# A change to a kernel

A Trainium2 kernel in raw Bass. Each change is traced through the code before it is run; then its result is given, and at the end why.

## The inputs

From the reference program:

~~~python
kernel_name = 'mk_gps_d1_gnn_r8_5834b6'
~~~

The reference program's inputs, by name, type and shape:

~~~text
x: float32 [6250, 256]
src: int32 [106250]
dst: int32 [106250]
L0_gnn_ln_w: float32 [256]
L0_gnn_ln_b: float32 [256]
L0_gnn_W1: float32 [256, 512]
L0_gnn_att_src1: float32 [8, 64]
L0_gnn_att_dst1: float32 [8, 64]
L0_gnn_b1: float32 [512]
L0_gnn_W2: float32 [512, 256]
L0_gnn_att_src2: float32 [1, 256]
L0_gnn_att_dst2: float32 [1, 256]
L0_gnn_b2: float32 [256]
L0_mix_t: float32 [4]
L0_mix_w_qkv: float32 [256, 384]
L0_mix_mem_kv: float32 [2, 4, 32, 4]
L0_mix_w_out: float32 [128, 256]
L0_mix_b_out: float32 [256]
L0_mix_g_out: float32 [256]
L0_mix_g_pre: float32 [256]
L0_ffn_gate_w: float32 [256, 8]
L0_ffn_gate_b: float32 [8]
L0_ffn_w1: float32 [8, 256, 1024]
L0_ffn_b1: float32 [8, 1024]
L0_ffn_w2: float32 [8, 1024, 256]
L0_ffn_b2: float32 [8, 256]
~~~

## The kernel

This version passes the check below. Parts that the changes do not touch are left out, as marked.

~~~python
from contextlib import ExitStack
import math
import concourse.bass as bass
from concourse import mybir
F32 = mybir.dt.float32
I32 = mybir.dt.int32
BF16 = mybir.dt.bfloat16
ALU = mybir.AluOpType
ACT = mybir.ActivationFunctionType
X = mybir.AxisListType.X
RMAX = bass.bass_isa.ReduceOp.max
IndexOn = bass.IndirectOffsetOnAxis
P = 128
# ... lines 14 to 22 left out
SLOTS = 2 * GROUPS + CROSS
# ... lines 24 to 47 left out
AT_W, AT_ID, AT_R, AT_NM = 2 * D, 2 * D + 1, 2 * D + 2, 2 * D + 3
# ... lines 49 to 100 left out
def paired(first, last):
    return first >= 0 and last < SLOTS // 4 and all(len(steps_of(n)) == 2 for n in range(first, last + 1))
# ... lines 103 to 106 left out
class Chain:
    def __init__(self, eng, sem):
        self.eng, self.sem, self.base, self.n = eng, sem, 0, 0
    def at(self, base):
        self.base, self.n = base, 0
    def link(self, ins):
        self.n += 1
        ins.then_inc(self.sem, 1)
        self.eng.wait_ge(self.sem, self.base + self.n)
    def closed(self, per_step):
        assert self.n == per_step, self.n
# ... lines 118 to 130 left out
def gps_program(nc, x, src, dst, ln_w, ln_b, W1, att_s1, att_d1, b1, W2, att_s2, att_d2, b2,
# ... lines 132 to 134 left out
    with root:
# ... lines 136 to 148 left out
            def sb(name, shape, dt=F32):
                return stack.enter_context(nc.sbuf_tensor(name, shape, dt))
            def sem(name):
                taken.append(nc.alloc_semaphore(name=name))
                return taken[-1]
            return sb, sem
        sb, sem = allocator(root)
        PS = root.enter_context(nc.psum_tensor("PS", [P, 8, 512], F32))
# ... lines 157 to 168 left out
        with ExitStack() as mid:
# ... lines 170 to 174 left out
            ADM = sb1("ADM1", [P, TILES, 2 * H1])
            SELF = sb1("SELF1", [P, TILES, H1])
            ACC = sb1("ACC1", [P, TILES, ROW1])
            dev.update(W2A=W2A, b1c=b1c, b1m=b1m, AD1=AD1)
            front(nc, allocator, dev, ACC)
            walk(nc, allocator, dev, LAYER1, table1, AD1, ADM, SELF, ACC)
            between(nc, allocator, dev, ACC, AD2)
# ... lines 182 to 186 left out
        dev.update(c1=c1, c2=c2, w1=w1, w2=w2)
        with ExitStack() as tokens:
# ... lines 189 to 193 left out
            with ExitStack() as mid:
                sb2, _ = allocator(mid)
                ADM = sb2("ADM2", [P, TILES, 2])
                SELF = sb2("SELF2", [P, TILES, 1])
                ACC = sb2("ACC2", [P, TILES, D + 1])
                walk2(nc, allocator, dev, table2, AD2, ADM, SELF, ACC, XR, weights[:, :])
# ... lines 200 to 202 left out
                XB = flat[:, 0:size].rearrange("p (u j n) -> p u j n", u=2, j=CT)
# ... lines 204 to 209 left out
def front(nc, allocator, dev, ACC):
    PS, ident, iota_row, ones, mean, rstd, unit, SRC, DST, TK, AD1 = (dev[k] for k in (
        "PS", "ident", "iota_row", "ones", "mean", "rstd", "unit", "SRC", "DST", "TK", "AD1"))
# ... lines 213 to 216 left out
    with ExitStack() as st:
        sb, sem = allocator(st)
# ... lines 219 to 245 left out
        own, fold_own, edge_own = sem("norm_own"), sem("fold_own"), sem("edge_own")
# ... lines 247 to 258 left out
        def _(sp):
# ... lines 260 to 263 left out
            for j, v in enumerate((dev["att_s1"], dev["att_d1"])):
# ... lines 265 to 273 left out
            for j, v in enumerate(("att_s2", "att_d2")):
# ... lines 275 to 315 left out
        def _(act):
# ... lines 317 to 326 left out
            def normal(t):
# ... lines 328 to 330 left out
                act.activation(Y[:, t % 4, :], xt[:, t, :], ACT.Identity, bias=nmr[:, t:t + 1], scale=rstd[:, t:t + 1]).then_inc(y_ready, 1)
            def copy(t):
# ... lines 333 to 335 left out
                for k in range(2):
                    last = act.activation(YT[:, t % 4, k, :], PS[:, 4 + t % 2, k * P:(k + 1) * P], ACT.Identity, bias=lb[:, k:k + 1], scale=lw[:, k:k + 1])
# ... lines 338 to 357 left out
        def _(pe):
# ... lines 359 to 375 left out
            def edges(k):
                if k > 1:
                    pe.wait_ge(edge_copied, k - 1)
                for j, part in enumerate((SF[:, k, 0:P], SF[:, k, P:GROUP], DF[:, k, 0:P], DF[:, k, P:GROUP])):
                    last = pe.transpose(PS[:, 6 + k % 2, j * PG:(j + 1) * PG], part, ident[0:PG, 0:PG])
                last.then_inc(edge_turned, 1)
            def across():
                pe.wait_ge(edge_copied, KT)
                for j, part in enumerate((SFV, DFV)):
# ... lines 385 to 412 left out
        def _(dve):
            own_, fold_, edge_ = Chain(dve, own), Chain(dve, fold_own), Chain(dve, edge_own)
# ... lines 415 to 422 left out
            def spread(p):
                a, b = FROM[p], FROM[p + 1]
                me, mo, ve, vo = (bn[:, a:b, c] for c in (1, 4, 2, 5))
                own_.link(dve.tensor_tensor(ta[:, a:b], me, mo, ALU.subtract))
# ... lines 427 to 437 left out
            def attention(k, then=lambda: None):
# ... lines 439 to 441 left out
                for j in range(2):
                    fold_.link(dve.tensor_tensor(prod[:, :].rearrange("p (a b) -> p a b", a=2), cols[:, :, 0:256],
                                                 att[:, j, :].rearrange("p (a b) -> p a b", a=2), ALU.mult))
                    fold_.link(dve.tensor_reduce(WA[:, k, ROW1 + 8 * j:ROW1 + 8 * j + 8],
                                                 prod[:, :].rearrange("p (h c) -> p h c", c=C1), X, ALU.add))
# ... lines 447 to 476 left out
            def edges_to_float(k):
# ... lines 478 to 484 left out
                edge_.link(dve.tensor_scalar(DF[:, k, :], DF[:, k, :], first_f[:, k:k + 1], None, ALU.subtract))
                dve.tensor_copy(D16[:, k, :], DF[:, k, :]).then_inc(rows_narrow, 1)
                if k == KT - 1:
# ... lines 488 to 490 left out
                    edge_.link(dve.tensor_scalar(DFV[:, :], DFV[:, :], first_v[:, :], None, ALU.subtract))
# ... lines 492 to 508 left out
            def second(k, j):
# ... lines 510 to 514 left out
                own_.link(dve.tensor_reduce(W2A[:, k, at:at + 1], prod[:, 0:D], X, ALU.add))
# ... lines 516 to 524 left out
            def extremes(j, a, b):
                dve.wait_ge(rows_ready, b)
                by_head = AD1[:, a:b, 0:H1].rearrange("p t h -> p h t")
                dve.tensor_reduce(ext[:, j, 0:H1], by_head, X, ALU.max)
                return dve.tensor_reduce(ext[:, j, H1:], by_head, X, ALU.min, negate=True)
# ... lines 530 to 569 left out
            ext_ = Chain(dve, ext_own)
            ext_.link(extremes(1, TILES - 4, TILES))
            dve.tensor_tensor(ext[:, 0, :], ext[:, 0, :], ext[:, 1, :], ALU.max).then_inc(ext_ready, 1)
            dve.wait_ge(ext_turned, 1)
            dve.tensor_reduce(extc[:, :], PS[0:2 * H1, 6, 0:P], X, ALU.max).then_inc(ext_most, 1)
def rounds(t, u, ring=2):
    return 16 * ((t - u) // ring) + 16 if isinstance(t, int) else (t - u) * (16 // ring) + 16
def rounds4(t, u):
    return (t - u) * 4 + 16
class Layer:
    def __init__(self, heads, row, wide, banks, logit_cols):
        self.heads = heads
        self.row = row
        self.wide = wide
        self.banks = banks
        self.logit_cols = logit_cols
LAYER1 = Layer(H1, ROW1, ROW1, 2, [256 + a * HALF + j for a in range(2) for j in range(4)])
LAYER2 = Layer(1, ROW2, D + 1, 1, [0])
def walk(nc, allocator, dev, layer, table, AD, ADM, SELF, ACC, arena=None):
    PS, ident, iota_row, ones, SRC, DST, TK = (dev[k] for k in (
        "PS", "ident", "iota_row", "ones", "SRC", "DST", "TK"))
    rows16, lanes = dev["rows16"], dev["lanes"]
    H, W = layer.heads, layer.wide
    tag = f"w{H}_"
    B = 4
    NB = SLOTS // B
    RING = 6
    CHUNK = 3
    assert SLOTS % B == 0
    with ExitStack() as st:
        sb, sem = allocator(st)
        place = sb if arena is None else carver(arena)
        G = place(tag + "G", [P, RING, B, layer.row])
        S = place(tag + "S", [P, RING, B, P])
        DR = sb(tag + "DR", [P, 2, CHUNK, B * P], BF16)
        ST = sb(tag + "ST", [P, 3, B, P], BF16)
        parts = sb(tag + "parts", [P, TILES, 3, 2 * H], BF16)
        node = sb(tag + "node", [P, 2, B, 2 * H])
        rest = sb(tag + "rest", [P, TILES, 2 * H])
        Z = sb(tag + "Z", [P, 2, B, H])
        PW = sb(tag + "PW", [P, RING, B, H])
        SW = None if H > 1 else place(tag + "SW", [P, 2, B, P])
        fetched = [sem(f"{tag}fetched{r}") for r in range(RING)]
        hot = sem(tag + "hot")
        row_in, st_ready = [sem(f"{tag}row_in{u}") for u in range(2)], sem(tag + "st_ready")
        spread = sem(tag + "spread")
        z_ready, weighed = sem(tag + "z_ready"), sem(tag + "weighed")
        scaled = sem(tag + "scaled")
        summed = sem(tag + "summed")
        merged = sem(tag + "merged")
        own = sem(tag + "logit_own")
        split, parts_ready = sem(tag + "split"), sem(tag + "parts_ready")
        act_scaled, raised = sem(tag + "act_scaled"), sem(tag + "raised")
        blank = None if H > 1 else place(tag + "blank", [P, ROWX])
        blank_ready, cleared = sem(tag + "blank_ready"), sem(tag + "cleared")
        exta = sb("x" + tag + "exta", [P, 2 * H])
        MX = sb("x" + tag + "MX", [P, TILES, H])
# ... lines 627 to 632 stand in the diff
        XG = place("x" + tag + "Gx", [P, layer.row])
        xidx = sb("x" + tag + "idx", [P, 1], I32)
        XS = place("x" + tag + "Sx", [P, P])
        off = sb("x" + tag + "off", [P, P])
        diag = S[:, 4:6, :, :].rearrange("p r b q -> p (r b) q")
        self_ready, own_scaled = sem(tag + "self_ready"), sem(tag + "own_scaled")
        mxs = sb("x" + tag + "mxs", [P, H])
        xreleased = sem("x" + tag + "x_released")
        xstaged, xfetched, xused = sem("x" + tag + "x_staged"), sem("x" + tag + "x_fetched"), sem("x" + tag + "x_used")
        cols, spread_out, xown = sem("x" + tag + "x_cols"), sem("x" + tag + "x_ps"), sem("x" + tag + "x_own")
        assert H > 1
        block = st.enter_context(nc.Block())
        def weights_of(r):
            return PS[:, 6 + r % 2, 6 * B * H:7 * B * H].rearrange("p (b c) -> p b c", b=B)
        def filled(q):
            return q * (16 * B) + 16 * B
        def tiles_of(kind, n):
            steps = steps_of(n)
            _, values = nc.values_load_multi_w_load_instructions(
                TK[0:1, steps[0][0]:steps[-1][0] + 1], engines=[kind], min_val=0, max_val=TILES - 1,
                skip_runtime_bounds_check_because="a tile is a row's number over 128, below the count of tiles")
            return values
        @block.sync
        def _(sp):
            for c in range(-(-NB // CHUNK)):
                if c > 1:
                    sp.wait_ge(st_ready, (c - 1) * CHUNK)
                w = min(CHUNK, NB - c * CHUNK)
                sp.dma_start(DR[:, c % 2, 0:w, :].rearrange("p n e -> p (n e)"),
                             rows16[c * CHUNK * B:(c * CHUNK + w) * B, :].rearrange("b e -> (b e)").partition_broadcast(P)).then_inc(row_in[c % 2], 16)
        @block.gpsimd
        def _(pool):
            def fetch(n, r, before=None):
                if before is not None:
                    pool.wait_ge(summed, sums_after(before))
                for b in range(B):
                    pool.indirect_dma_start(G[:, r, b, :], None, table, IndexOn(ap=SRC[:, n * B + b:n * B + b + 1], axis=0)).then_inc(fetched[r], 16)
            fetch(0, 0)
            for n in range(1, RING):
                fetch(n, n)
            pool.wait_ge(flag_ready, 1)
            with pool.If(pool.value_load(wide[0:1, 0:1], min_val=0, max_val=1) > 0):
                for s, _ in tiles(pool, 0, SLOTS, 1):
                    pool.wait_ge(xused, s + 1)
                    pool.wait_ge(xstaged, s + 1)
                    pool.sem_inc(xreleased, 1)
                    pool.indirect_dma_start(XG[:, :], None, table, IndexOn(ap=xidx[:, 0:1], axis=0)).then_inc(xfetched, 16)
            for n in range(NB - RING):
                fetch(n + RING, n % RING, At(None, RING, n))
        @block.scalar
        def _(act):
            def weigh(n, r):
                act.wait_ge(z_ready, n + 1)
                if H == 8:
                    act.activation(weights_of(r), Z[:, r % 2, :, :], ACT.Exp).then_inc(raised, 1)
                    out = G[:, r, :, :].rearrange("p b (a c) -> p b a c", a=2)[:, :, :, 4 * C1:]
                    act.activation(out, Z[:, r % 2, :, :].rearrange("p b (a c) -> p b a c", a=2), ACT.Exp).then_inc(weighed, 1)
                else:
                    act.activation(PW[:, r, :, :], Z[:, r % 2, :, :], ACT.Exp).then_inc(weighed, 1)
            def scale_last(n, r):
                if H == 8:
                    act.wait_ge(weighed, n + 1)
                    for h in range(H):
                        at, w = h // 4 * HALF + h % 4 * C1, h // 4 * HALF + 4 * C1 + h % 4
                        feat = G[:, r, B - 1, at:at + C1]
                        last = act.activation(feat, feat, ACT.Copy, scale=G[:, r, B - 1, w:w + 1])
                    last.then_inc(act_scaled, 1)
            def scale_own(t):
                for h in range(H):
                    at = h // 4 * HALF + h % 4 * C1
                    last = act.activation(ACC[:, t, at:at + C1], ACC[:, t, at:at + C1], ACT.Copy, scale=SELF[:, t, h:h + 1])
                last.then_inc(own_scaled, 1)
            act.wait_ge(flag_ready, 1)
            with act.If(act.value_load(wide[0:1, 0:1], min_val=0, max_val=1) > 0):
                act.activation(xidx[:, :], SRC[:, 0:1], ACT.Copy).then_inc(xstaged, 1)
                for s, _ in tiles(act, 1, SLOTS, 1):
                    act.wait_ge(xfetched, 16 * s)
                    act.activation(xidx[:, :], SRC[:, bass.ds(s, 1)], ACT.Copy).then_inc(xstaged, 1)
            act.wait_ge(xz_ready, 1)
            act.activation(SELF[:, :, :], XZ[:, :, :], ACT.Exp).then_inc(self_ready, 1)
            act.wait_ge(self_ready, 1)
            act.activation(ACC[:, :, :].rearrange("p t (a c) -> p (t a) c", a=2)[:, :, 4 * C1:],
                           SELF[:, :, :].rearrange("p t (a h) -> p (t a) h", a=2), ACT.Copy).then_inc(own_scaled, 1)
            scale_own(TILES - 1)
            weigh(0, 0)
            scale_own(TILES - 2)
            scale_own(TILES - 3)
            weigh(1, 1)
            scale_last(0, 0)
            for t in range(TILES - SCALAR_OWN, TILES - 3):
                scale_own(t)
            def step(n, r):
                scale_last(n + 1, (r + 1) % RING)
                weigh(n + 2, (r + 2) % RING)
            for b in places(act, 0, NB - RING, RING):
                n, r = b.n, b.slot(RING)
                step(n, r)
            for n in range(NB - RING, NB - 3):
                step(n, n % RING)
            scale_last(NB - 2, (NB - 2) % RING)
            weigh(NB - 1, (NB - 1) % RING)
            scale_last(NB - 1, (NB - 1) % RING)
        @block.tensor
        def _(pe):
            def spread_nodes(n):
                r, steps, t = n % RING, steps_of(n), tiles_of(mybir.EngineType.PE, n)
                if n < 3:
                    pe.wait_ge(st_ready, n + 1)
                if n > 1:
                    pe.wait_ge(scaled, 2 * n - 2)
                for (_, j, slots), at in zip(steps, t):
                    for b in slots:
                        last = pe.matmul(PS[:, 6 + r % 2, b * 6 * H:(b + 1) * 6 * H], ST[:, r % 3, b, :],
                                         parts[:, bass.ds(at, 1), :, :].rearrange("p a i b -> p (a i b)"), start=True, stop=True)
                last.then_inc(spread, 1)
            def sum_up(n, r, at, k, _, slots):
                if n < 3 or n >= NB - 3:
                    pe.wait_ge(scaled, 2 * n + slots[0] // 2 + 1)
                if H == 8 and B - 1 in slots:
                    pe.wait_ge(act_scaled, n + 1)
                if k > 2 and not (paired(n - 2, n) and 0 in slots):
                    pe.wait_ge(merged, k - 1)
                for b in slots:
                    for a in range(layer.banks):
                        if H == 8:
                            lhsT, rhs = S[:, r, b, :], G[:, r, b, a * HALF:(a + 1) * HALF]
                        else:
                            lhsT, rhs = SW[:, r % 2, b, :], G[:, r, b, 1:1 + W]
                        last = pe.matmul(PS[:, 2 * at + a, 0:W // layer.banks], lhsT, rhs, start=b == slots[0], stop=b == slots[-1])
                last.then_inc(summed, 1)
            def step(n):
                for at, step_ in zip(seats_of(n, 3), steps_of(n)):
                    sum_up(n, n % RING, at, *step_)
                if n < NB - 3:
                    spread_nodes(n + 3)
            pe.wait_ge(flag_ready, 1)
            with pe.If(pe.value_load(wide[0:1, 0:1], min_val=0, max_val=1) > 0):
                for s, _ in tiles(pe, 0, SLOTS, 1):
                    pe.wait_ge(cols, s + 1)
                    for h in range(H):
                        o = PS[:, h // 4, (h % 4) * P:(h % 4 + 1) * P]
                        pe.matmul(o, ones[:, :], diag[:, h, :], start=True, stop=False)
                        last = pe.matmul(o, off[:, :], ident[:, :], start=False, stop=True)
                    last.then_inc(spread_out, 1)
            pe.wait_ge(parts_ready, 1)
            for n in range(3):
                spread_nodes(n)
            for n in range(NB):
                step(n)
        @block.vector
        def _(dve):
            def one_hot(n, half):
                two = slice(2 * half, 2 * half + 2)
                last = dve.tensor_tensor(S[:, n % RING, two, :], one(iota_row[:, :], 1, 2), one(DST[:, n * B + 2 * half:n * B + 2 * half + 2], 2, P), ALU.is_equal)
                if half:
                    last.then_inc(hot, 1)
            def turned_hot(n):
                u, v = divmod(n % (2 * CHUNK), CHUNK)
                if v == 0:
                    dve.wait_ge(row_in[u], n // (2 * CHUNK) * 16 + 16)
                dve.tensor_scalar(ST[:, n % 3, :, :].rearrange("p b e -> p (b e)"), DR[:, u, v, :], lanes[:, 0:1], None, ALU.is_equal).then_inc(st_ready, 1)
            def logits(n, between=lambda b: None):
                r = n % RING
                dve.wait_ge(spread, n + 1)
# ... lines 797 to 816 stand in the diff
                    dve.wait_ge(raised, n + 1)
                if b == 1:
                    dve.wait_ge(weighed, n + 1)
                row = G[:, r, b, :].rearrange("p (a c) -> p a c", a=2)
                feat = row[:, :, 0:4 * C1].rearrange("p a (h c) -> p a h c", h=4)
                weight = weights_of(r)[:, b, :].rearrange("p (a c) -> p a c", a=2)
                last = dve.tensor_tensor(feat, feat, one(weight, 3, C1), ALU.mult)
                if b > 0:
                    last.then_inc(scaled, 1)
            def merge(t, at, k, _, slots):
                dve.wait_ge(summed, k + 1)
                acc = ACC[:, bass.ds(t, 1), :].rearrange("p t (a c) -> p (t a) c", a=2)
                dve.tensor_tensor(acc, acc, PS[:, 2 * at:2 * at + 2, 0:HALF], ALU.add).then_inc(merged, 1)
            def scale_own(a, b):
                for t in range(a, b):
                    feat = ACC[:, t, :].rearrange("p (a c) -> p a c", a=2)[:, :, 0:4 * C1].rearrange("p a (h c) -> p a h c", h=4)
                    weight = SELF[:, t, :].rearrange("p (a h) -> p a h", a=2)
                    dve.tensor_tensor(feat, feat, one(weight, 3, C1), ALU.mult).then_inc(own_scaled, 1)
            left = []
# ... lines 836 to 864 stand in the diff
            dve.tensor_tensor(MX[:, :, :], AD[:, :, 0:H], AD[:, :, H:2 * H], ALU.add).then_inc(bound_own, 1)
            dve.tensor_tensor(XZ[:, :, :], one(exta[:, 0:H], 1, TILES), AD[:, :, H:2 * H], ALU.add).then_inc(bound_own, 1)
            dve.tensor_tensor(S[:, 0:4, :, :].rearrange("p r b q -> p (r b) q"), one(iota_row[:, :], 1, 4 * B),
                              one(DST[:, 0:4 * B], 2, P), ALU.is_equal).then_inc(hot, 4)
# ... lines 869 to 875 stand in the diff
                def largest(k, slots):
                    t = dve.value_load(TK[0:1, bass.ds(k, 1)], min_val=0, max_val=TILES - 1)
                    xown_.at(1 + slots[0] * per)
                    for s in slots:
                        dve.wait_ge(xfetched, 16 * s + 16)
                        xown_.link(dve.tensor_scalar(XS[:, :], iota_row[:, :], DST[:, bass.ds(s, 1)], None, ALU.is_equal))
                        xown_.link(dve.tensor_scalar(off[:, :], XS[:, :], 1.0, BIG, ALU.subtract, ALU.mult))
                        for h, c in enumerate(layer.logit_cols):
                            xown_.link(dve.tensor_scalar(diag[:, h, :], ident[:, :], XG[:, c:c + 1], None, ALU.mult))
                        dve.sem_inc(xused, 1)
                        dve.sem_inc(cols, 1)
                        dve.wait_ge(spread_out, s + 1)
                        if H == 8:
                            xown_.link(dve.tensor_reduce(mxs[:, :].rearrange("p (a b) -> p a b", a=2),
                                                         PS[:, 0:2, :].rearrange("p a (b e) -> p a b e", b=4), X, ALU.max))
                        else:
                            xown_.link(dve.tensor_reduce(mxs[:, :], PS[:, 0, 0:P], X, ALU.max))
                        m = MX[:, bass.ds(t, 1), :].rearrange("p a b -> p (a b)")
                        xown_.link(dve.tensor_tensor(m, m, mxs[:, :], ALU.max))
                    xown_.closed(len(slots) * per)
                for c in range(KT):
                    for half in range(2):
                        at_step, at_slot = (PG + VPB) * c + HALF_STEPS * half, 4 * BLOCK * c + HALF_SLOTS * half
                        for k, _ in tiles(dve, 0, 2 * SEAT, 1):
                            largest(k + at_step, (2 * k + at_slot, 2 * k + at_slot + 1))
                        for v, _ in tiles(dve, 0, VPB if half == 0 else 0, 1):
                            largest(v + at_step + 2 * SEAT, (v + at_slot + 4 * SEAT,))
# ... lines 903 to 914 stand in the diff
            split_.link(dve.tensor_tensor(rest[:, :, :], rest[:, :, :], parts[:, :, 1, :], ALU.subtract))
            dve.tensor_copy(parts[:, :, 2, :], rest[:, :, :]).then_inc(parts_ready, 1)
            for n in range(3):
                turned_hot(n)
            dve.wait_ge(self_ready, 1)
            scale_own(0, FIRST_OWN)
            logits(0, lambda i: turned_hot(3) if i == 0 else None)
            scale_own(FIRST_OWN, FIRST_OWN + 2)
            for b in range(B - 1):
                scale(0, b)
            logits(1)
            scale_own(FIRST_OWN + 2, TILES - SCALAR_OWN)
            dve.wait_ge(own_scaled, 1 + TILES)
            for n in range(NB - 1):
                step(n, hots=n < NB - 4, more=n < NB - 2)
            for t, at, step_ in left + list(zip(tiles_of(mybir.EngineType.DVE, NB - 1), seats_of(NB - 1, 3), steps_of(NB - 1))):
                dve.wait_ge(merged, step_[0] + 1)
                merge(t, at, *step_)
MIX = {"prepare": (2, 0, 1, 3), "keys": (5, TILES, 1, 5), "context": (59, 2 * (TILES // 4), 1, 5), "fold": (88, 0, 1, 5),
       "queries": (94, TILES, 2, 22)}
def schedule(eng, first, last):
    at = first
    for stage, (start, items, every, depth) in MIX.items():
        for n in places(eng, at, start, 6):
            yield n, None, None, 0
        body = start + items * every
        for lo, hi in ((start, min(start + depth, body + depth)), (start + depth, body), (max(body, start + depth), body + depth)):
            for n in places(eng, lo, hi, 6 * every):
                m = n.base - start
                yield n, stage, At(n.loop, n.step // every, m // every), m % every
        at = body + depth
    for n in places(eng, at, last, 6):
        yield n, None, None, 0
def walk2(nc, allocator, dev, table, AD, ADM, SELF, ACC, XR, rings):
    PS, ident, iota_row, ones, SRC, DST, TK = (dev[k] for k in (
        "PS", "ident", "iota_row", "ones", "SRC", "DST", "TK"))
    mean, rstd, unit, x, xbuf = (dev[k] for k in ("mean", "rstd", "unit", "x", "xbuf"))
    rows16, lanes = dev["rows16"], dev["lanes"]
    W = D + 1
    B = 4
    NB = SLOTS // B
    RING = 6
    CHUNK = 3
    PAIRS = MIX["context"][1] + 1
    SUMS = (0, 2, 4, 5)
    assert SLOTS % B == 0
    with ExitStack() as st:
        sb, sem = allocator(st)
        place = carver(rings)
        G = place("w1_G", [P, RING, B, ROW2])
        SW = place("w1_SW", [P, 2, B, P])
        DR = sb("w1_DR", [P, 2, CHUNK, B * P], BF16)
        HS = place("w1_HS", [P, 2, ROW2])
        ST = sb("w1_ST", [P, 3, B, P], BF16)
        q = place("w1_q", [P, 2, QK])
        parts = sb("w1_parts", [P, TILES, 3, 2], BF16)
        node = sb("w1_node", [P, 2, B, 2])
# ... lines 972 to 976 left out
        st_ready, spread, z_ready, weighed, scaled, summed, merged, own, split, parts_ready = (
            sem("w1_" + n) for n in ("st_ready", "spread", "z_ready", "weighed", "scaled", "summed", "merged",
                                     "logit_own", "split", "parts_ready"))
        early = carver(XR[:, :, :].rearrange("p t n -> p (t n)"))
        ext, exta, extc = sb("xw1_ext", [P, 2]), sb("xw1_exta", [P, 2]), sb("xw1_extc", [2, 1])
# ... lines 982 to 989 left out
        ext_ready, ext_all, bound_own, flag_ready, xz_ready, xreleased, xstaged, xfetched, xused, cols, spread_out, xown, zeroed = (
            sem("xw1_" + n) for n in ("ext_ready", "ext_all", "bound_own", "flag_ready", "self_logits", "released", "staged", "fetched",
                                      "used", "cols", "ps", "own", "zeroed"))
# ... lines 993 to 1041 left out
        def _(sp):
# ... lines 1043 to 1053 left out
            def mine(t):
# ... lines 1055 to 1078 left out
            def chunk(c):
                if c > 1:
                    sp.wait_ge(st_ready, (c - 1) * CHUNK)
                w = min(CHUNK, NB - c * CHUNK)
                sp.dma_start(DR[:, c % 2, 0:w, :].rearrange("p n e -> p (n e)"),
                             rows16[c * CHUNK * B:(c * CHUNK + w) * B, :].rearrange("b e -> (b e)").partition_broadcast(P)).then_inc(row_in[c % 2], 16)
            for n in range(NB):
# ... lines 1086 to 1092 left out
                if 3 <= n < 5:
                    mine(n - 3)
                if 13 <= n < TILES + 11:
                    mine(n - 11)
# ... lines 1097 to 1103 left out
        def _(pool):
# ... lines 1105 to 1119 left out
            for n in range(NB - RING):
                fetch(n + RING, n % RING, At(None, RING, n))
        @block.scalar
        def _(act):
            def weigh(n, r):
                act.wait_ge(z_ready, n + 1)
                act.activation(PW[:, r, :, :], Z[:, r % 2, :, :], ACT.Exp).then_inc(weighed, 1)
            def keys(a):
                def normal(t):
                    if t.among(TILES):
# ... lines 1130 to 1135 left out
                        act.activation(YA[:, t.slot(2), :], XA[:, t.slot(6), :], ACT.Identity, bias=column(nmu, t.n), scale=column(unit, t.n)).then_inc(a_y, 1)
# ... lines 1137 to 1171 left out
            def queries(a, phase):
                def normal(t):
                    if t.among(TILES):
# ... lines 1175 to 1180 left out
                        act.activation(YC[:, :], raw(t.n), ACT.Identity, bias=column(nmu, t.n), scale=column(unit, t.n)).then_inc(c_y, 1)
# ... lines 1182 to 1220 left out
            for at in range(HALFWAY, TILES, 4):
                some = range(at, min(at + 4, TILES))
                act.activation(ACC[:, some[0]:some[-1] + 1, :], ones[:, 0:1].unsqueeze(1).to_broadcast([P, len(some), W]),
                               ACT.Copy, scale=0.0).then_inc(zeroed, 1)
# ... lines 1225 to 1236 left out
            for b, mixing, a, phase in schedule(act, 0, NB - RING):
# ... lines 1238 to 1245 left out
            for n in range(NB - RING, NB - 3):
                step(n, n % RING)
            weigh(NB - 1, (NB - 1) % RING)
        @block.tensor
        def _(pe):
            def spread_nodes(b_, t=None):
# ... lines 1252 to 1254 left out
                if not isinstance(n, int) or n > 1:
                    pe.wait_ge(z_ready, n - 1)
                for (_, j, slots), at in zip(steps_of(b_), t):
                    for b in slots:
# ... lines 1259 to 1261 left out
            def sum_up(n, r, at, k, _, slots):
                pe.wait_ge(scaled, 2 * n + slots[0] // 2 + 1)
                if not isinstance(n, int) or k > len(SUMS) - 1:
                    pe.wait_ge(merged, k + 2 - len(SUMS))
                for b in slots:
                    last = pe.matmul(PS[:, SUMS[at], 0:W], SW[:, r % 2, b, :], G[:, r, b, 1:1 + W], start=b == slots[0], stop=b == slots[-1])
                last.then_inc(summed, 1)
            def step(b, mixing=None, a=None):
                n, r = b.n, b.slot(RING)
                t, mine = tiles_of(pe, b.back(-3)) if b.among(NB - 3) else None, steps_of(b)
                seats = seats_of(b, len(SUMS))
                for at, step_ in list(zip(seats, mine))[:len(mine) // 2]:
                    sum_up(n, r, at, *step_)
                if b.among(NB - 3):
# ... lines 1276 to 1282 left out
                for at, step_ in list(zip(seats, mine))[len(mine) // 2:]:
                    sum_up(n, r, at, *step_)
# ... lines 1285 to 1393 left out
            for b, mixing, a, phase in schedule(pe, 1, NB - 3):
# ... lines 1395 to 1399 left out
            for n in range(NB - 3, NB):
                for at, step_ in zip(seats_of(n, len(SUMS)), steps_of(n)):
                    sum_up(n, n % RING, at, *step_)
        @block.vector
        def _(dve):
            mix_ = Chain(dve, mix_own)
# ... lines 1406 to 1411 left out
            def logits(n, r, rounds, between=lambda b: None):
# ... lines 1413 to 1415 left out
                dve.tensor_reduce(node[:, r % 2, :, :], PS[:, 6 + r % 2, 0:B * 6].rearrange("p (b i c) -> p b c i", b=B, i=3), X, ALU.add).then_inc(own, 1)
                between(0)
                dve.wait_ge(own, 4 * n + 1)
                dve.tensor_tensor(z, G[:, r, :, 0:1], node[:, r % 2, :, 0:1], ALU.add).then_inc(own, 1)
                between(1)
                dve.wait_ge(own, 4 * n + 2)
                dve.scalar_tensor_tensor(z, z, SLOPE, z, ALU.mult, ALU.max).then_inc(own, 1)
                between(2)
                dve.wait_ge(own, 4 * n + 3)
                dve.tensor_tensor(z, z, node[:, r % 2, :, 1:2], ALU.subtract).then_inc(own, 1)
                dve.wait_ge(own, 4 * n + 4)
                dve.tensor_scalar(z, z, 1.0, None, ALU.min).then_inc(z_ready, 1)
                between(3)
            def scale(n, r, j):
                dve.wait_ge(weighed, n + 1)
                for b in (2 * j, 2 * j + 1):
                    last = dve.tensor_scalar(SW[:, r % 2, b, :], iota_row[:, :], DST[:, bass.ds(n * B + b, 1)],
                                             PW[:, r, b, :], ALU.is_equal, ALU.mult)
                last.then_inc(scaled, 1)
            def merge(at, k, _, slots):
                t = tile_of(dve, k)
                dve.wait_ge(summed, k + 1)
                dve.wait_ge(merged, k + 1)
                acc = ACC[:, bass.ds(t, 1), :].rearrange("p t c -> p (t c)")
                dve.tensor_tensor(acc, acc, PS[:, SUMS[at], 0:W], ALU.add).then_inc(merged, 1)
            def step(b, more=True):
                n, r = b.n, b.slot(RING)
                scale(n + 1, (r + 1) % RING, 0)
                if not b.fixed or n > 0:
                    merge(seats_of(b.back(1), len(SUMS))[-1], *steps_of(b.back(1))[-1])
                scale(n + 1, (r + 1) % RING, 1)
                for at, step_ in list(zip(seats_of(b, len(SUMS)), steps_of(b)))[:-1]:
                    merge(at, *step_)
                if more:
                    logits(n + 2, (r + 2) % RING, b.back(-2).round(RING),
                           lambda c: turned_hot(b.back(-4)) if c == 0 and b.among(NB - 4) else None)
            def prepare(m):
# ... lines 1453 to 1462 left out
                if m == 2:
# ... lines 1464 to 1469 left out
                    mix_.link(dve.tensor_reduce(kmx[:, TILES:TILES + 1], KE[:, N:N + MEM], X, ALU.max))
            def add_mine(t, b):
                if t.among(TILES):
                    dve.wait_ge(merged, steps_of(b)[-2][0] + 2)
# ... lines 1474 to 1480 left out
            def keys(a, b):
                add_mine(a.back(2), b)
                t = a.back(5)
                if t.among(TILES):
                    rows = LAST if t.fixed and t.base == TILES - 1 else P
                    dve.wait_ge(a_copied, t.n + 1)
                    last = dve.tensor_reduce(column(kmx, t.n), KE[:, bass.ds(t.n * P, rows)], X, ALU.max)
                    if t.fixed and t.base == TILES - 1:
                        mix_.link(last)
                        dve.tensor_reduce(nkm[:, :], kmx[:, :], X, ALU.max, negate=True).then_inc(keys_max, 1)
            def fold(m):
                if m == 0:
                    dve.wait_ge(b_used, PAIRS)
                    mix_.link(dve.tensor_reduce(ks[:, :], kg[:, :], X, ALU.add))
# ... lines 1495 to 1503 left out
            def queries(a, phase):
                def largest(t):
                    if t.among(TILES):
                        dve.wait_ge(c_q, t.n + 1)
                        dve.tensor_reduce(nqm[:, t.slot(2), :], PS[:, 3, 0:QK].rearrange("p (h d) -> p h d", h=MH), X, ALU.max,
# ... lines 1509 to 1539 left out
            norm_, finish_ = Chain(dve, norm_own), Chain(dve, d_own)
            bound_ = Chain(dve, bound_own)
            by_head = AD[:, :, 0:1].rearrange("p t h -> p h t")
            dve.tensor_reduce(ext[:, 0:1], by_head, X, ALU.max)
            dve.tensor_reduce(ext[:, 1:2], by_head, X, ALU.min, negate=True).then_inc(ext_ready, 1)
            dve.sem_inc(merged, 1)
# ... lines 1546 to 1552 left out
            dve.tensor_reduce(extc[:, :], PS[0:2, 6, 0:P], X, ALU.max).then_inc(ext_most, 1)
            dve.wait_ge(ext_all, 1)
            bound_.link(dve.tensor_copy(exta[:, :], PS[:, 7, 0:2]))
            bound_.link(dve.tensor_copy(MX[:, :, :], one(exta[:, 0:1], 1, TILES)))
            bound_.link(dve.tensor_tensor(xspread[:, :], exta[:, 0:1], exta[:, 1:2], ALU.add))
            bound_.link(dve.tensor_reduce(widest[:, :], xspread[:, :], X, ALU.max))
            dve.tensor_scalar(wide[:, :], widest[:, :], SPREAD, None, ALU.is_gt).then_inc(flag_ready, 1)
            dve.wait_ge(flag_ready, 1)
            with dve.If(dve.value_load(wide[0:1, 0:1], min_val=0, max_val=1) > 0):
                xown_ = Chain(dve, xown)
                xown_.link(dve.tensor_copy(MX[:, :, :], AD[:, :, 0:1]))
                dve.sem_inc(xused, 1)
                def largest(k, slots):
                    t = dve.value_load(TK[0:1, bass.ds(k, 1)], min_val=0, max_val=TILES - 1)
                    xown_.at(1 + slots[0] * 5)
                    for s in slots:
                        dve.wait_ge(xfetched, 16 * s + 16)
                        xown_.link(dve.tensor_scalar(XS[:, :], iota_row[:, :], DST[:, bass.ds(s, 1)], None, ALU.is_equal))
                        xown_.link(dve.tensor_scalar(off[:, :], XS[:, :], 1.0, BIG, ALU.subtract, ALU.mult))
# ... lines 1572 to 1575 left out
                        xown_.link(dve.tensor_reduce(mxs[:, :], PS[:, 0, 0:P], X, ALU.max))
                        m = MX[:, bass.ds(t, 1), :].rearrange("p a b -> p (a b)")
                        xown_.link(dve.tensor_tensor(m, m, mxs[:, :], ALU.max))
                    xown_.closed(len(slots) * 5)
# ... lines 1580 to 1586 left out
            bound_.link(dve.tensor_copy(ADM[:, :, 0:1], AD[:, :, 1:2]))
            bound_.link(dve.tensor_tensor(XZ[:, :, :], MX[:, :, :], AD[:, :, 1:2], ALU.add))
            bound_.link(dve.scalar_tensor_tensor(ADM[:, :, 1:2], XZ[:, :, :], SLOPE, XZ[:, :, :], ALU.mult, ALU.max))
            bound_.link(dve.tensor_tensor(XZ[:, :, :], AD[:, :, 0:1], AD[:, :, 1:2], ALU.add))
            bound_.link(dve.scalar_tensor_tensor(XZ[:, :, :], XZ[:, :, :], SLOPE, XZ[:, :, :], ALU.mult, ALU.max))
            dve.tensor_tensor(XZ[:, :, :], XZ[:, :, :], ADM[:, :, 1:2], ALU.subtract).then_inc(xz_ready, 1)
            split_ = Chain(dve, split)
            split_.link(dve.tensor_copy(parts[:, :, 0, :], ADM[:, :, :]))
            split_.link(dve.tensor_tensor(rest[:, :, :], ADM[:, :, :], parts[:, :, 0, :], ALU.subtract))
            split_.link(dve.tensor_copy(parts[:, :, 1, :], rest[:, :, :]))
            split_.link(dve.tensor_tensor(rest[:, :, :], rest[:, :, :], parts[:, :, 1, :], ALU.subtract))
# ... lines 1598 to 1601 left out
            scale(0, 0, 0)
            scale(0, 0, 1)
            step(At(None, RING, 0))
            for b, mixing, a, phase in schedule(dve, 1, NB - 4):
# ... lines 1606 to 1614 left out
            for n in (NB - 4, NB - 3):
                step(At(None, RING, n))
            step(At(None, RING, NB - 2), more=False)
            for step_ in steps_of(NB - 2)[-1:] + steps_of(NB - 1):
                merge(step_[0] % len(SUMS), *step_)
def between(nc, allocator, dev, ACC, AD2):
    PS, ident, table1, table2 = (dev[k] for k in ("PS", "ident", "table1", "table2"))
# ... lines 1622 to 1627 left out
    with ExitStack() as st:
        sb, sem = allocator(st)
# ... lines 1630 to 1633 left out
        own, units = sem("f_own"), sem("f_units")
# ... lines 1635 to 1654 left out
        def _(dve):
            own_ = Chain(dve, own)
# ... lines 1657 to 1676 left out
            def curve(g, between):
                for k in range(FT):
                    linear(g, k)
                    between(k)
# ... lines 1681 to 1693 left out
        def _(act):
# ... lines 1695 to 1715 left out
            for g in range(1, GR):
                mine = members(g)
                for k in range(FT):
                    if g + 1 < GR:
                        exps(g + 1, k)
                    if k < len(mine):
                        store(mine[k] - 1)
                        rows(mine[k])
            store(TILES - 1)
        @block.tensor
        def _(pe):
            def turn(g, k):
# ... lines 1728 to 1731 left out
                for j, t in enumerate(who):
# ... lines 1733 to 1747 left out
            for g in range(1, GR):
# ... lines 1749 to 1751 left out
                for j, t in enumerate(members(g)):
# ... lines 1753 to 1764 left out
def deliver(nc, allocator, dev, ACC, XR, weights_in, XB, first_in):
    PS, ident, ones, iota_row, xbuf, out = (dev[k] for k in ("PS", "ident", "ones", "iota_row", "xbuf", "out"))
# ... lines 1767 to 1770 left out
    with ExitStack() as st:
        sb, sem = allocator(st)
# ... lines 1773 to 1791 left out
        x1_ready, own, record = sem("r_x1_ready"), sem("r_own"), sem("r_record")
# ... lines 1793 to 1824 left out
        def _(dve):
            own_ = Chain(dve, own)
# ... lines 1827 to 1844 left out
            def spread(g):
# ... lines 1846 to 1851 left out
                own_.link(dve.tensor_tensor(ta[:, s], bn[:, s, 1], bn[:, s, 4], ALU.subtract))
# ... lines 1853 to 1858 left out
            def choose(g):
# ... lines 1860 to 1870 left out
                own_.link(dve.tensor_tensor(LG[:, s, :], raw, LG[:, s, :], ALU.subtract))
                own_.link(dve.tensor_tensor(LG[:, s, :], LG[:, s, :], each(r1[:, s]), ALU.mult))
                own_.link(dve.tensor_tensor(LG[:, s, :], LG[:, s, :], all_(gb[:, :]), ALU.add))
                own_.link(dve.tensor_reduce(lmax[:, s], LG[:, s, :], X, ALU.max))
                own_.link(dve.tensor_tensor(CU[:, s, :], LG[:, s, :], each(lmax[:, s]), ALU.is_equal))
                dve.tensor_tensor(EXL[:, s, :], LG[:, s, :], each(lmax[:, s]), ALU.subtract).then_inc(shifted, 1)
                own_.link(dve.tensor_tensor(CU[:, s, :], CU[:, s, :], all_(order[:, :]), ALU.mult))
                own_.link(dve.tensor_reduce(first[:, s], CU[:, s, :], X, ALU.max))
                dve.tensor_tensor(OH[:, s, :], all_(order[:, :]), each(first[:, s]), ALU.is_equal).then_inc(hot, 1)
                dve.wait_ge(hot, g + 1)
                if g < LASTG:
                    own_.link(dve.tensor_reduce(MORE[:, :], OH[:, s, :].rearrange("p t e -> p e t"), X, ALU.add))
                    own_.link(dve.tensor_tensor(BASE[:, g + 1, :], BASE[:, g, :], MORE[:, :], ALU.add))
            def assign(g):
# ... lines 1885 to 1887 left out
                own_.link(dve.tensor_reduce(place[:, s], CU[:, s, :], X, ALU.add))
# ... lines 1889 to 1894 left out
                own_.link(dve.tensor_reduce(psum_[:, s], EXL[:, s, :], X, ALU.add))
# ... lines 1896 to 1973 left out
def experts(nc, allocator, dev, weights_in, XB, XN, first_in):
    PS, ident, xbuf, out = (dev[k] for k in ("PS", "ident", "xbuf", "out"))
# ... lines 1976 to 1979 left out
    with ExitStack() as st:
        sb, sem = allocator(st)
# ... lines 1982 to 1994 left out
        turned, copied, up, relu, down, own, o_ready = (sem("e_" + n) for n in ("turned", "copied", "up", "relu", "down", "own", "o_ready"))
# ... lines 1996 to 2017 left out
        def _(pe):
# ... lines 2019 to 2029 left out
            def widen(e, u):
                pe.wait_ge(copied, 4 * e + 4)
                pe.wait_ge(weights_in[u], (e - u) * 32 + 64)
                for c, (at, n) in enumerate(CH):
# ... lines 2034 to 2063 left out
        def _(act):
            def norm(u, j):
                act.activation(XN[:, u, j, :], XB[:, u, j, 0:D], ACT.Identity, bias=XB[:, u, j, AT_NM - D:AT_NM - D + 1],
                               scale=XB[:, u, j, AT_R - D:AT_R - D + 1]).then_inc(normed, 1)
            def expert(e, u, more=True):
# ... lines 2069 to 2071 left out
                for c, (at, n) in enumerate(CH):
# ... lines 2073 to 2082 left out
                for j in range(CT):
# ... lines 2084 to 2086 left out
                    act.activation(CW[0:n, r, :], c2[0:n, u, :], ACT.Copy, scale=XB[0:n, u, j, AT_W - D:AT_W - D + 1]).then_inc(bias_ready, 1)
# ... lines 2088 to 2110 left out
        def _(dve):
            own_ = Chain(dve, own)
# ... lines 2113 to 2184 left out
~~~

## The check

Each version is built for the chip and then run in the instruction-level simulator with its race detector on. The run must end, and the outputs must be finite and agree with the reference within bounds. A version can fail by a data race, a semaphore race, a deadlock, NaN or inf, wrong values, a read of memory that it has not written, or a refusal by the build. The simulator fills memory that was never written with NaN and refuses most reads of bytes that still belong to an earlier tile.

## Change 1, to the kernel above

~~~diff
--- before.py
+++ after.py
@@ -627,6 +627,8 @@
         XZ = sb("x" + tag + "Zb", [P, TILES, H])
         xspread = sb("x" + tag + "spread", [P, H])
         widest = sb("x" + tag + "widest", [P, 1])
+        most, shift = sb("x" + tag + "most", [P, 1]), sb("x" + tag + "shift", [P, 1])
+        shift_ready = sem("x" + tag + "shift_ready")
         wide = sb("x" + tag + "wide", [P, 1], I32)
         bound_own = sem("x" + tag + "bound_own")
         flag_ready, xz_ready = sem("x" + tag + "flag_ready"), sem("x" + tag + "self_logits")
@@ -797,20 +799,19 @@
                 dve.tensor_reduce(node[:, r % 2, :, :], PS[:, 6 + r % 2, 0:B * 6 * H].rearrange("p (b i c) -> p b c i", b=B, i=3), X, ALU.add).then_inc(own, 1)
                 dve.wait_ge(fetched[r], filled(n // RING))
                 between(0)
-                dve.wait_ge(own, 4 * n + 1)
+                dve.wait_ge(own, 3 * n + 1)
                 a_src = G[:, r, :, :].rearrange("p b (a c) -> p b a c", a=2)[:, :, :, 4 * C1:]
                 a_dst = node[:, r % 2, :, 0:H].rearrange("p b (a c) -> p b a c", a=2)
                 z4 = Z[:, r % 2, :, :].rearrange("p b (a c) -> p b a c", a=2)
                 z = Z[:, r % 2, :, :]
                 dve.tensor_tensor(z4, a_src, a_dst, ALU.add).then_inc(own, 1)
                 between(1)
-                dve.wait_ge(own, 4 * n + 2)
+                dve.wait_ge(own, 3 * n + 2)
                 dve.scalar_tensor_tensor(z, z, SLOPE, z, ALU.mult, ALU.max).then_inc(own, 1)
                 between(2)
-                dve.wait_ge(own, 4 * n + 3)
-                dve.tensor_tensor(z, z, node[:, r % 2, :, H:2 * H], ALU.subtract).then_inc(own, 1)
-                dve.wait_ge(own, 4 * n + 4)
-                dve.tensor_scalar(z, z, 1.0, None, ALU.min).then_inc(z_ready, 1)
+                dve.wait_ge(own, 3 * n + 3)
+                dve.scalar_tensor_tensor(z, z, shift[:, 0:1], node[:, r % 2, :, H:2 * H], ALU.subtract, ALU.subtract).then_inc(z_ready, 1)
+                between(3)
             def scale(n, b):
                 r = n % RING
                 if b == 0:
@@ -836,29 +837,34 @@
             def step(n, hots=True, more=True):
                 mine = list(zip(tiles_of(mybir.EngineType.DVE, n), seats_of(n, 3), steps_of(n)))
                 scale(n + 1, 0)
+                scale(n + 1, 1)
+                if left:
+                    dve.wait_ge(merged, mine[0][2][0])
                 for t, at, step_ in left:
                     merge(t, at, *step_)
-                scale(n + 1, 1)
-                dve.wait_ge(merged, mine[0][2][0] + 1)
                 scale(n + 1, 2)
-                for i, (t, at, step_) in enumerate(mine[:-1]):
-                    if i:
+                def earlier():
+                    for t, at, step_ in mine[:-1]:
                         dve.wait_ge(merged, step_[0] + 1)
-                    merge(t, at, *step_)
-                left[:] = mine[-1:]
+                        merge(t, at, *step_)
+                    left[:] = mine[-1:]
                 def between(i):
                     if i == 0 and n < NB - 4:
                         turned_hot(n + 4)
-                    if i == 1:
-                        dve.wait_ge(merged, mine[-1][2][0] + 1)
-                    if i in (1, 2) and hots:
-                        one_hot(n + 4, i - 1)
+                    if i in (1, 3) and hots:
+                        one_hot(n + 4, i // 2)
+                    if i == 2:
+                        earlier()
                 if more:
                     logits(n + 2, between)
-            bound_ = Chain(dve, bound_own)
+                else:
+                    earlier()
+            bound_, split_ = Chain(dve, bound_own), Chain(dve, split)
             bound_.link(dve.tensor_copy(exta[:, :], PS[:, 7, 0:2 * H]))
             bound_.link(dve.tensor_tensor(xspread[:, :], exta[:, 0:H], exta[:, H:2 * H], ALU.add))
             bound_.link(dve.tensor_reduce(widest[:, :], xspread[:, :], X, ALU.max))
+            bound_.link(dve.tensor_reduce(most[:, :], exta[:, 0:H], X, ALU.max))
+            dve.tensor_scalar(shift[:, :], most[:, :], 0.0, None, ALU.max).then_inc(shift_ready, 1)
             dve.tensor_scalar(wide[:, :], widest[:, :], SPREAD, None, ALU.is_gt).then_inc(flag_ready, 1)
             dve.sem_inc(merged, 1)
             dve.tensor_copy(ADM[:, :, 0:H], AD[:, :, H:2 * H]).then_inc(bound_own, 1)
@@ -869,7 +875,7 @@
             dve.wait_ge(flag_ready, 1)
             with dve.If(dve.value_load(wide[0:1, 0:1], min_val=0, max_val=1) > 0):
                 xown_ = Chain(dve, xown)
-                dve.wait_ge(bound_own, 6)
+                dve.wait_ge(bound_own, 7)
                 xown_.link(dve.tensor_copy(MX[:, :, :], AD[:, :, 0:H]))
                 dve.sem_inc(xused, 1)
                 per = H + 4
@@ -903,12 +909,13 @@
                 xown_.at(1 + SLOTS * per)
                 xown_.link(dve.tensor_tensor(XZ[:, :, :], MX[:, :, :], AD[:, :, H:2 * H], ALU.add))
                 xown_.link(dve.tensor_tensor(MX[:, :, :], AD[:, :, 0:H], AD[:, :, H:2 * H], ALU.add))
-            dve.wait_ge(bound_own, 6)
+            dve.wait_ge(bound_own, 7)
             dve.scalar_tensor_tensor(ADM[:, :, H:2 * H], XZ[:, :, :], SLOPE, XZ[:, :, :], ALU.mult, ALU.max).then_inc(bound_own, 1)
             dve.scalar_tensor_tensor(MX[:, :, :], MX[:, :, :], SLOPE, MX[:, :, :], ALU.mult, ALU.max).then_inc(bound_own, 1)
-            dve.wait_ge(bound_own, 8)
+            dve.wait_ge(bound_own, 9)
             dve.tensor_tensor(XZ[:, :, :], MX[:, :, :], ADM[:, :, H:2 * H], ALU.subtract).then_inc(xz_ready, 1)
-            split_ = Chain(dve, split)
+            dve.wait_ge(shift_ready, 1)
+            split_.link(dve.tensor_scalar(ADM[:, :, H:2 * H], ADM[:, :, H:2 * H], shift[:, 0:1], None, ALU.subtract))
             split_.link(dve.tensor_copy(parts[:, :, 0, :], ADM[:, :, :]))
             split_.link(dve.tensor_tensor(rest[:, :, :], ADM[:, :, :], parts[:, :, 0, :], ALU.subtract))
             split_.link(dve.tensor_copy(parts[:, :, 1, :], rest[:, :, :]))
~~~

### Trace

1. The diff, hunk by hunk.
 - Allocations: `most`, `shift` ([P,1] fp32) and the semaphore `shift_ready`.
 - `logits`: `own` goes from 4 to 3 counts per group. The subtract and the `min` with 1.0 become one `scalar_tensor_tensor` with `shift`. `between(3)` is added.
 - `step`: `scale(n + 1, 1)` moves ahead of the `left` merges. The wait on `merged` before `scale(n + 1, 2)` goes. The other merges move into `earlier()` at `between(2)`. One-hot halves sit at i = 1 and 3.
 - Setup: `bound_own` gains a link, and `shift` is computed.
 - Flag branch and after: waits 6, 6, 8 become 7, 7, 9. `ADM[:, :, H:2H]` has `shift` subtracted before the split.

2. `bound_own`. The links are `exta`, `xspread`, `widest`, `most`, giving 4. The ADM copy, MX and XZ bring it to 7. The two in-place updates bring it to 9, so the three waits match. `shift` reads `most` after the link's wait for 4, and `wait_ge(shift_ready, 1)` comes before its first use.

3. `own`. Per group the increments are the reduce, the add and the leaky step, so 3. Group n waits 3n+1, 3n+2, 3n+3: for n = 0 these are 1, 2, 3, and for n = 10 they are 31, 32, 33. `z_ready` stays one per group, and `weigh` waits n+1. No other use of `own` is printed in `walk`.

4. Values. Does dropping the clamp admit inf? For an edge with a real node row, the result is z − shift − (bound − shift) = z − bound, as before. For a slot entry whose one-hot row is empty, `node` is 0 and the result is leaky(a_src) − shift. `shift` is max(largest a_src over heads, 0) from the broadcast `exta`, so that result is at most 0 and Exp stays finite. SELF's logits use XZ, computed from ADM before the shift. The operands are legal: `shift[:, 0:1]` is a per-partition scalar, and both tensor inputs are SBUF tiles starting at partition 0.

5. ADM in place. `XZ = MX − ADM` reads ADM, and the next Vector instruction writes it. The Trainium skill's VectorE page describes the engine as not starting the next operation until the pipe empties, apart from instructions that are not held. Both start at quadrant 0 and the write streams behind the reads, so the overwrite does not reach an unread element. `split_` links each following step, so `parts` sees the shifted values.

6. Merge counts. `dve.sem_inc(merged, 1)` starts the count at 1, so merge k has completed once `merged` is k+2. The left merge is k0−1, where k0 is the first step of `mine`. Its new wait `merged >= k0` means merges through k0−2 are done, which suffices. `earlier()` waits k+1 per merge, and the epilogue does too. For n = 0, `left` is empty. For n = NB−2, `more` is false and `earlier()` still runs, leaving the last step for the epilogue.

7. Deadlock? In Vector step n, `logits(n + 2)` waits `spread >= n + 3`. The tensor engine issues that spread at the end of its step n−1, after `scaled >= 2n + 2`, meaning `scale(n, 2)`, which ran in Vector step n−1. Its sums in step n−1 need merges only through the last k minus 3, already issued. `earlier()` in step n waits for sums of group n, which need `scale(n)` and older merges. No cycle appears.

8. S and ST rings. `one_hot(n + 4, ·)` overwrites the slot summed for group n−2. The left merge for group n−1 has waited for later sums, so the slot is free. `turned_hot(n + 4)` overwrites ST read by `spread_nodes(n + 1)`, and `spread >= n + 3` covers it.

9. The accumulator seats need care. Sum k writes PS banks `2 * at + a` of a three-seat ring, so it reuses the seat of sum k−3, which merge k−3 must have read. The explicit guard is `pe.wait_ge(merged, k - 1)`. It is skipped by `if k > 2 and not (paired(n - 2, n) and 0 in slots)`. What orders the first sum of a paired group then? Number the steps 2n and 2n+1, up to a constant. The seat's previous reader is merge 2n−3, the last step of group n−2, which is `left` in Vector step n−1.

10. Middle trips. Before sums of group n, the tensor engine has run `spread_nodes(n + 2)` with `pe.wait_ge(scaled, 2 * n - 2)`, here 2(n+2)−2 = 2n+2. That is the increment of `scale(n, 2)`. In the new step the order is scale 0, scale 1, left merge, scale 2. The increment comes from an instruction behind the merge on the Vector queue, which the skill's PSUM page calls strict FIFO; an older `scale(n, 0)` is likewise covered by a later increment. The old explicit wait for merge 2n−3 is gone, but an ordering through scale 2 remains.

11. Last trips. `if n < NB - 3: spread_nodes(n + 3)` makes the last spread `spread_nodes(NB - 1)`, issued in tensor step NB−4 with `scaled >= 2NB − 4`. For n = NB−2 that is only 2n, so scale 2 of group n is not implied. The remaining wait is `pe.wait_ge(scaled, 2 * n + slots[0] // 2 + 1)`. With slots beginning at 0 it is 2n+1, the increment of `scale(n, 1)`.

12. Before the change, `scale(n, 1)` was issued after the left merge, so 2n+1 came from behind it. Now `scale(n + 1, 1)` stands ahead of `for t, at, step_ in left`. In Vector step NB−3, `scale(NB−2, 1)` raises `scaled` to 2n+1, and only then is merge 2n−3 issued to read `PS[:, 2 * at:2 * at + 2, 0:HALF]`. The tensor engine may start sum 2n into those same two banks at once.

13. Does another wait close it? The second sum of group NB−3 is k = 2n−1 and waits `merged >= 2n − 2`, which covers merges through 2n−4, one short. `act_scaled` is awaited only for the step holding slot 3, and then for its own group. The Vector wait `merged >= mine[0][2][0]` holds back the merge, not the tensor engine. Nothing orders the two.

14. Is the exemption active there? `steps_of` is left out, but the wide branch shows the layout: the last half of each block is `2 * SEAT` steps of two slots, with the one-slot steps only in half 0. The tail groups of four slots therefore have two steps each. `paired(NB − 3, NB − 1)` needs SEAT at least 3 and `paired(NB − 4, NB − 2)` at least 4; the schedule's reach past group 94 makes small seats unlikely. For n = NB−1 the same holds: wait 2n+1, merge 2n−3 behind it.

15. Weighing. The shift arithmetic, the counts and the middle trips hold. The fault is at the tail: the first sum of group NB−2, then of NB−1, overwrites a PSUM seat while the left merge may still be reading it. The PSUM page adds that a TensorE write against a VectorE read in one bank and quadrant is a collision. The ordering is missing on every schedule, so a race detector should report it before values are compared. The forecast is a data race.

Verdict before the run: it fails with a data race (chance of passing: 8 in 100).

### Result

The version failed with a data race.

~~~text
PsumBankConflict: PSUM bank conflict (core 0): PE WRITE(PS) and the earlier DVE READ(PS) both use PSUM bank 2, partitions 0-31, and nothing orders them: the earlier instruction is DVE instruction #2974 and engine PE is only synchronized with DVE instructions through #2973.
Prior Instruction I-25462 : DVE TensorTensor out=[dt.float32@ACC1_set:R[DVE_tmp_25467][[25480, 128], [1, 520]]] in=[dt.float32@ACC1_set:R[DVE_tmp_25467][[25480, 128], [1, 520]], dt.float32@PS_set+1024:[[4096, 128], [512, 2], [1, 260]]] op=AluOpType.add  update:S[w8_merged]++1
Current Instruction I-14664 :  PE Matmult wait:S[w8_scaled]>=437 out=[dt.float32@PS_set+1024:[[4096, 128], [1, 260]]] in=[dt.float32@w8_G_set+4160:[[12480, 128], [1, 260]], dt.float32@w8_S_set+1024:[[3072, 128], [1, 128]]] start_tensor_calc=True stop_tensor_calc=False tile_size=(128, 128) tile_position=(0, 0) 
~~~

## Trying a fix

Steps 11 to 13 found this fault. PE's `S[w8_scaled]>=437` is 2n+1 with n = 218; it reaches DVE only through #2973, while left merge #2974 still reads bank 2. The last two groups need the `merged` wait that the `paired` exemption skips.

~~~diff
--- before.py
+++ after.py
@@ -753,5 +753,5 @@
                 if H == 8 and B - 1 in slots:
                     pe.wait_ge(act_scaled, n + 1)
-                if k > 2 and not (paired(n - 2, n) and 0 in slots):
+                if k > 2 and not (n < NB - 2 and paired(n - 2, n) and 0 in slots):
                     pe.wait_ge(merged, k - 1)
                 for b in slots:
~~~

For groups NB-2 and NB-1 the first sum now waits `merged >= k - 1`; with the initial increment that means merge k-3 has finished reading the seat. That merge needs only sum k-3, already issued by PE, so no cycle arises. Earlier groups keep the order through `spread_nodes(n + 2)` and scale 2. No count or allocation changes. The remaining risk is a hidden second race or a value error from the shift. Chance of passing: 88 in 100.

The patched version passed the check.

The run confirms that the order missing before a first sum in the last two groups was the fault. The message names one such sum (n = 218); that the other was exposed too rests on the trace and on `steps_of`, which is left out. The patched version was not run on a chip. It cures the fault and keeps all of change 1, giving up the overlap of those two sums with the left merge. The forecast's "needs only sum k-3" is too narrow: the merge also waits on `merged` and stands behind `scale(n, 0)` and `scale(n, 1)`, which wait for ACT. Neither needs sum k, so no cycle arises.

## Why change 1 failed

The deciding rule is that a reused seat needs its reader's completion; it is in the message and the PSUM page. In the passing kernel the left merge stood ahead of `scale(n + 1, 1)`, so the first increment of `scaled` for a group already came from behind that merge, and the skipped `merged` wait was safe in the tail groups too. That page calls a TensorE write against a VectorE read in one bank and quadrant a hardware error, so a chip would be exposed too (not run).

The trace in hindsight. The forecast was right, and for the right cause. Steps 11 and 12 decided it, and both hold. One detail of step 2 is false and harmless: of its "two in-place updates" only that of `MX` is in place, while the other writes `ADM` from `XZ`; the count of 9 stands. Step 14 rested on left-out `steps_of` and on a guess about SEAT; the message settles that the exemption was active for the group it names, since a wait for `merged >= k - 1` would have ordered the two instructions. Step 5's in-place write of ADM rested on a loose reading of the pipe rule; the patched version passed with it, which settles nothing for a chip.

To carry over. When a semaphore increment is moved ahead of other work on its engine, list every wait on that semaphore that silently covered that work, and check the last loop trips, where a stronger neighbouring wait may no longer be issued.
